# A change to a kernel

A Trainium2 kernel in Tile for eight cores. Each change is traced through the code before it is run; then its result is given, and at the end why.

## The inputs

From the reference program:

~~~python
kernel_name = 'mk_prb_d1_jaxref_r8_355042'
~~~

The reference program's inputs, by name, type and shape, before any split over the cores:

~~~text
L0_attn_hidden_states: bfloat16 [4, 256, 256]
L0_attn_w_qkvz: bfloat16 [8192, 256]
L0_attn_w_ba: bfloat16 [64, 256]
L0_attn_conv_w: bfloat16 [6144, 1, 4]
L0_attn_A_log: bfloat16 [32]
L0_attn_dt_bias: bfloat16 [32]
L0_attn_norm_weight: bfloat16 [64]
L0_attn_w_out: bfloat16 [256, 2048]
L0_ffn_SU_ug: bfloat16 [256]
L0_ffn_SU_dp: bfloat16 [1024]
L0_ffn_Wscale_ug: bfloat16 [2048]
L0_ffn_Wscale_dp: bfloat16 [256]
L0_ffn_W_up: bfloat16 [1024, 256]
L0_ffn_W_gate: bfloat16 [1024, 256]
L0_ffn_W_down: bfloat16 [256, 1024]
~~~

## The kernel

This version passes the check below.

~~~python
import numpy as np
import ml_dtypes
import concourse.bass as bass
from concourse import mybir
BF = mybir.dt.bfloat16
F32 = mybir.dt.float32
I16 = mybir.dt.int16
AF = mybir.ActivationFunctionType
ALU = mybir.AluOpType
AX8 = ("core_a", "core_b", "hbm")
def input_shard_spec():
    return {
        "L0_attn_w_qkvz": (AX8, None),
        "L0_attn_w_ba": (AX8, None),
        "L0_attn_A_log": (AX8,),
        "L0_attn_dt_bias": (AX8,),
        "L0_attn_w_out": (None, AX8),
        "L0_ffn_W_up": (AX8, None),
        "L0_ffn_W_gate": (AX8, None),
        "L0_ffn_SU_dp": (AX8,),
    }
def _hadamard(n):
    h = np.ones((1, 1))
    while h.shape[0] < n:
        h = np.block([[h, h], [h, -h]])
    return h
def _consts():
    bf = ml_dtypes.bfloat16
    p = np.arange(128)
    s = np.arange(8)
    r32 = p % 32
    ident = np.eye(128)
    id8c = (p[:, None] % 8 == s[None, :]) * 1.0
    m7 = np.tile((s == 7) * 1.0, (128, 1))
    ex = np.repeat((r32[:, None] // 8 == np.arange(4)[None, :]) * 1.0, 8, 1)
    up = ex * np.tile((s[None, :] > p[:, None] % 8) * -1.0, (1, 4))
    lv8 = np.repeat((r32[:, None] // 8 == 2 * np.arange(2)[None, :]) * 1.0, 8, 1)
    lv16 = np.tile(((r32 < 16) * 1.0)[:, None], (1, 16))
    blk2 = np.kron(np.eye(2), np.ones((64, 1)))
    id32 = np.tile(np.eye(32), (4, 1))
    small = np.concatenate([id8c, m7, ex, up, lv8, lv16, id32, blk2, np.zeros((128, 6))], 1)
    blk64 = np.kron(np.eye(2), np.ones((64, 64))) / 64.0
    triu = (p[:, None] <= p[None, :]) * 1.0
    c1 = np.concatenate([ident, small, triu], 1).astype(bf)
    causal = np.where(p[:, None] <= p[None, :], 0.0, -30000.0)
    rsel = np.stack([(p[:, None] == 8 * (p[None, :] // 8) + i) * 1.0 for i in range(1, 7)], 1).reshape(128, -1)
    c2 = np.concatenate([np.tile(causal, (1, 4)), rsel, _hadamard(128), blk64, ident / 8.0], 1).astype(bf)
    selg = np.zeros((64, 8, 128))
    selc = np.zeros((64, 2, 4, 128))
    sel2 = np.zeros((64, 2, 128))
    for u in range(8):
        for k in range(3):
            selg[k * 8 + u, u, :] = 1.0
            selc[32 + k * 8 + u, u // 4, u % 4, :] = 1.0
    for pr in range(2):
        for hh in range(2):
            for k in range(3):
                sel2[k * 8 + 4 + pr * 2 + hh, pr, hh * 64 : hh * 64 + 64] = 1.0
    cs = np.concatenate([selg.reshape(64, -1), selc.reshape(64, -1), sel2.reshape(64, -1)], 1).astype(bf)
    h8 = _hadamard(8).astype(np.float32)
    return c1, c2, cs, h8
def kernel(tc, ins, outs):
    nc = tc.nc
    c1_np, c2_np, cs_np, h8_np = _consts()
    d_c1 = nc.inline_tensor(c1_np, "c_one")
    d_c2 = nc.inline_tensor(c2_np, "c_two")
    d_cs = nc.inline_tensor(cs_np, "c_sel")
    d_h8 = nc.inline_tensor(h8_np, "c_h8")
    V, S, G, T, SY = nc.vector, nc.scalar, nc.gpsimd, nc.tensor, nc.sync
    x_d = ins["L0_attn_hidden_states"]
    with (
        nc.allow_low_precision(reason="bf16 operands, fp32 accumulation"),
        tc.sbuf_pool(name="cst", bufs=1) as cst,
        tc.sbuf_pool(name="wk", bufs=2) as wk,
        tc.sbuf_pool(name="w8", bufs=6) as w8,
        tc.psum_pool(name="psf", bufs=2) as ppf,
        tc.psum_pool(name="ps0", bufs=3) as pp0,
        tc.psum_pool(name="ps1", bufs=3) as pp1,
    ):
        def ps(name, shape=(128, 512), dt=F32, hf=None):
            pool = ppf if hf is None else (pp0, pp1)[hf]
            return pool.tile(list(shape), dt, name=name, tag="ps")
        def sb(name, shape, dt=BF):
            return cst.tile(list(shape), dt, name=name)
        xt = sb("xt", [128, 8, 256])
        xv = x_d[:].rearrange("a s h -> (a s) h").rearrange("(n p) h -> p n h", p=128)
        c1 = sb("c1", c1_np.shape)
        for i in range(4):
            SY.dma_start(out=xt[:, 2 * i : 2 * i + 2, :], in_=xv[:, 2 * i : 2 * i + 2, :])
        SY.dma_start(out=c1[:], in_=d_c1[:])
        W = sb("W", [128, 2, 4, 256])
        wv = ins["L0_attn_w_qkvz"][:].rearrange("(pr hh t d) i -> hh d pr t i", pr=2, hh=2, t=4)
        for hh in range(2):
            for pr in range(2):
                SY.dma_start(out=W[64 * hh : 64 * hh + 64, pr], in_=wv[hh, :, pr])
        S.preload_act_table_set("natural_log_exp_and_others")
        ident = c1[:, 0:128]
        o = 128
        id8c, m7 = c1[:, o : o + 8], c1[:, o + 8 : o + 16]
        mex = c1[:, o + 16 : o + 48].rearrange("p (q s) -> p q s", q=4)
        mup = c1[:, o + 48 : o + 80].rearrange("p (q s) -> p q s", q=4)
        mlv = [c1[:, o + 80 : o + 96].bitcast(I16), c1[:, o + 96 : o + 112].bitcast(I16)]
        id32 = c1[:, o + 112 : o + 144]
        blk2 = c1[:, o + 144 : o + 146]
        triub = c1[:, o + 152 : o + 280]
        wba = sb("wba", [8, 256])
        SY.dma_start(out=wba[:], in_=ins["L0_attn_w_ba"][:])
        pid = SY.partition_id()
        cw = sb("cw", [128, 3, 2, 4])
        cwv = ins["L0_attn_conv_w"][:].rearrange("(ty n) o k -> ty n (o k)", ty=3)
        for ty in (1, 0, 2):
            SY.dma_start(
                out=cw[:, ty], in_=cwv[ty, bass.ds(pid * 256, 256), :].rearrange("(pr p) k -> p pr k", p=128)
            )
        adt = sb("adt", [128, 2, 4])
        SY.dma_start(out=adt[:, 0, :], in_=ins["L0_attn_A_log"][:].unsqueeze(0).broadcast_to([128, 4]))
        SY.dma_start(out=adt[:, 1, :], in_=ins["L0_attn_dt_bias"][:].unsqueeze(0).broadcast_to([128, 4]))
        cs = sb("cs", cs_np.shape[:0] + (64, cs_np.shape[1]))
        SY.dma_start(out=cs[:], in_=d_cs[:])
        selg = cs[:, 0:1024].rearrange("p (u n) -> p u n", u=8)
        selc = cs[:, 1024:2048].rearrange("p (c n) -> p c n", c=2)
        sel2 = cs[:, 2048:2304].rearrange("p (r n) -> p r n", r=2)
        c2 = sb("c2", c2_np.shape)
        SY.dma_start(out=c2[:], in_=d_c2[:])
        causal = c2[:, 0:512]
        rsel = c2[:, 512:1280].rearrange("p (i n) -> p i n", i=6)
        had, blk64, id8 = c2[:, 1280:1408], c2[:, 1408:1536], c2[:, 1536:1664]
        xo = sb("xo", [128, 256])
        SY.dma_start(out=xo[:], in_=x_d[:].rearrange("a s h -> (a s) h")[bass.ds(pid * 128, 128), :])
        wug = sb("wug", [128, 2, 256])
        SY.dma_start(out=wug[:, 0, :], in_=ins["L0_ffn_W_up"][:])
        SY.dma_start(out=wug[:, 1, :], in_=ins["L0_ffn_W_gate"][:])
        wdn = sb("wdn", [128, 2, 1024])
        SY.dma_start(out=wdn[:], in_=ins["L0_ffn_W_down"][:].rearrange("(t p) i -> p t i", p=128))
        wo = sb("wo", [128, 2, 256])
        SY.dma_start(out=wo[:], in_=ins["L0_attn_w_out"][:].rearrange("(t p) i -> p t i", p=128))
        nw = sb("nw", [128, 1])
        for hh in range(2):
            SY.dma_start(out=nw[64 * hh : 64 * hh + 64, :], in_=ins["L0_attn_norm_weight"][:].unsqueeze(1))
        su = sb("su", [128, 2])
        SY.dma_start(out=su[:], in_=ins["L0_ffn_SU_ug"][:].rearrange("(t p) -> p t", p=128))
        sud = sb("sud", [128, 1])
        SY.dma_start(out=sud[:], in_=ins["L0_ffn_SU_dp"][:].unsqueeze(1))
        wsd = sb("wsd", [128, 256])
        SY.dma_start(out=wsd[:], in_=ins["L0_ffn_Wscale_dp"][:].unsqueeze(0).broadcast_to([128, 256]))
        wsg = sb("wsg", [128, 2])
        wsv = ins["L0_ffn_Wscale_ug"][:].rearrange("(g n) -> g n", g=2)
        for g in range(2):
            SY.dma_start(out=wsg[:, g : g + 1], in_=wsv[g, bass.ds(pid * 128, 128)].unsqueeze(1))
        h8 = sb("h8", [128, 8], F32)
        SY.dma_start(out=h8[:], in_=d_h8[bass.ds(pid, 1), :].broadcast_to([128, 8]))
        eps_ln = sb("eps_ln", [128, 1], F32)
        V.memset(eps_ln[:], 1e-5)
        eps_k = sb("eps_k", [128, 1], F32)
        V.memset(eps_k[:], 1e-6)
        eps_o = sb("eps_o", [128, 1], F32)
        V.memset(eps_o[:], 64e-12)
        P = sb("P", [128, 3, 2, 4, 260])
        V.memset(P[:].rearrange("p t r b s -> p (t r b) s")[:, :, 0:3], 0.0)
        SPL = sb("SPL", [128, 4, 64])
        V.memset(SPL[:], 0.0)
        st = sb("st", [128, 8, 6], F32)
        mv = sb("mv", [128, 8, 2], F32)
        rstd = sb("rstd", [128, 8], F32)
        nmr = sb("nmr", [128, 8], F32)
        xn = sb("xn", [128, 8, 256])
        xnT = sb("xnT", [128, 2, 1024])
        def bn(n):
            V.bn_stats(st[:, n, :], xt[:, n, :])
        def ln_rstd(h):
            for n in range(4 * h, 4 * h + 4):
                V.bn_aggr(mv[:, n, :], st[:, n, :])
            sl = slice(4 * h, 4 * h + 4)
            S.activation(rstd[:, sl], mv[:, sl, 1], AF.Ln, bias=eps_ln[:])
            S.activation(rstd[:, sl], rstd[:, sl], AF.Exp, scale=-0.5)
        def ln_apply(h):
            sl = slice(4 * h, 4 * h + 4)
            V.scalar_tensor_tensor(nmr[:, sl], mv[:, sl, 0], -1.0, rstd[:, sl], op0=ALU.mult, op1=ALU.mult)
            for n in range(4 * h, 4 * h + 4):
                if n % 2 == 0:
                    S.activation(
                        xn[:, n, :], xt[:, n, :], AF.Identity, bias=nmr[:, n : n + 1], scale=rstd[:, n : n + 1]
                    )
                else:
                    V.tensor_scalar(
                        xn[:, n, :], xt[:, n, :], mv[:, n, 0:1], rstd[:, n : n + 1], op0=ALU.subtract, op1=ALU.mult
                    )
        def ln_tr(h):
            pt = ps("pt", (128, 2, 512), BF, hf=h)
            for n in (1, 0, 3, 2):
                for k in range(2):
                    T.transpose(
                        pt[:, k, 128 * n : 128 * n + 128], xn[:, 4 * h + n, 128 * k : 128 * k + 128], ident
                    )
            V.tensor_copy(xnT[:, :, 512 * h : 512 * h + 512], pt[:])
        for n in range(4):
            bn(n)
        ln_rstd(0)
        bn(4)
        bn(5)
        ln_apply(0)
        bn(6)
        bn(7)
        ln_rstd(1)
        WT = sb("WT", [128, 2, 8, 128])
        for k in range(2):
            pt = ps("pw", (128, 8, 128), BF, hf=k)
            for i in range(8):
                T.transpose(pt[:, i, :], W[:, i // 4, i % 4, 128 * k : 128 * k + 128], ident)
            if k == 0:
                S.copy(WT[:, k], pt[:])
            else:
                V.tensor_copy(WT[:, k], pt[:])
        ln_tr(0)
        def wt(k, pr, ty):
            return WT[:, k, pr * 4 + ty, :]
        dg = sb("dg", [128, 3, 2, 4, 128])
        def diag(ty, eng):
            for pr in range(2):
                for t in range(4):
                    eng.tensor_scalar(dg[:, ty, pr, t, :], ident, cw[:, ty, pr, t : t + 1], None, op0=ALU.mult)
        diag(1, V)
        ln_apply(1)
        ln_tr(1)
        triu = sb("triu", [128, 128], F32)
        G.tensor_copy(triu[:], triub)
        wbT = sb("wbT", [128, 2, 8])
        pt = ps("pb", (128, 2, 8), BF)
        for k in range(2):
            T.transpose(pt[:, k, :], wba[:, 128 * k : 128 * k + 128], c1[0:8, 0:8])
        V.tensor_copy(wbT[:], pt[:])
        diag(2, G)
        hb = []
        for hf in range(2):
            d = dict(
                E=sb(f"E{hf}", [128, 16, 128]),
                BA=sb(f"BA{hf}", [128, 16, 2, 128]),
                Bx=sb(f"Bx{hf}", [128, 16, 128]),
                N64=sb(f"N64{hf}", [128, 16, 64]),
                Y6=sb(f"Y6{hf}", [128, 16, 64]),
                Y7=sb(f"Y7{hf}", [128, 16, 128]),
                TF=sb(f"TF{hf}", [128, 16, 128]),
                S1=sb(f"S1{hf}", [128, 2, 2, 128]),
                R=sb(f"R{hf}", [128, 2, 2, 4, 128]),
            )
            hb.append(d)
        def preset(hf):
            d = hb[hf]
            G.memset(d["N64"][0:32, :, 32:64], 0.0)
            G.memset(d["S1"][:].rearrange("p b r n -> p (b r n)").bitcast(F32), 0.0)
            G.memset(d["Bx"][:].rearrange("p u n -> p (u n)").bitcast(F32), 0.0)
            G.tensor_copy(d["Y6"][:, :, 32:64], id32.unsqueeze(1).broadcast_to([128, 16, 32]))
            G.tensor_copy(
                d["Y7"][64:128, :, 64:128], ident[64:128, 64:128].unsqueeze(1).broadcast_to([64, 16, 64])
            )
        X = sb("X", [128, 2, 8, 4], F32)
        X2 = sb("X2", [128, 2, 8, 4], F32)
        A4 = sb("A4", [128, 4], F32)
        g = sb("g", [128, 8, 4], F32)
        Gc = sb("Gc", [128, 32], F32)
        sG = sb("sG", [128, 32], F32)
        eG = sb("eG", [128, 32], F32)
        Gs = sb("Gs", [128, 4, 8], F32)
        def split3(dst, src, eng):
            for k in range(3):
                eng.tensor_copy(dst[:, :, 8 * k : 8 * k + 8], src)
                if k < 2:
                    eng.tensor_tensor(src, src, dst[:, :, 8 * k : 8 * k + 8], op=ALU.subtract)
        def gates():
            pb = ps("pba", (128, 8, 8))
            for n in range(8):
                for k in range(2):
                    T.matmul(
                        pb[:, n, :], lhsT=xnT[:, k, 128 * n : 128 * n + 128], rhs=wbT[:, k, :], start=k == 0, stop=k == 1
                    )
            S.activation(A4[:], adt[:, 0, :], AF.Exp)
            yield
            pbv = pb[:].rearrange("p n (h two) -> p two n h", two=2)
            V.tensor_tensor(X[:, 0], pbv[:, 1], adt[:, 1, :].unsqueeze(1).broadcast_to([128, 8, 4]), op=ALU.add)
            V.tensor_scalar(X[:, 1], pbv[:, 0], -1.0, None, op0=ALU.mult)
            V.scalar_tensor_tensor(X2[:], X[:], -1.0, X[:], op0=ALU.mult, op1=ALU.min)
            S.activation(X2[:], X2[:], AF.Exp)
            S.activation(X2[:], X2[:], AF.Ln, bias=1.0)
            yield
            V.scalar_tensor_tensor(X[:], X[:], 0.0, X2[:], op0=ALU.max, op1=ALU.add)
            V.tensor_tensor(g[:], X[:, 0], A4[:].unsqueeze(1).broadcast_to([128, 8, 4]), op=ALU.mult)
            V.tensor_scalar(g[:], g[:], -1.0, -104.0, op0=ALU.mult, op1=ALU.max)
            pg = ps("pg", (128, 32))
            T.matmul(pg[:], lhsT=triu[:], rhs=g[:].rearrange("p a b -> p (a b)"), start=True, stop=True)
            yield
            V.tensor_copy(Gc[:], pg[:])
            S.activation(eG[:], pg[:], AF.Exp)
            V.tensor_tensor(sG[:], Gc[:], X[:, 1].rearrange("p a b -> p (a b)"), op=ALU.add)
            split3(SPL[:, :, 0:24], Gc[:].rearrange("p (b u) -> p b u", b=4), G)
            yield
        kq = sb("kq", [128, 2, 4, 2, 2, 128])
        ksq = sb("ksq", [128, 2, 4, 256])
        qsq = sb("qsq", [128, 2, 4, 256])
        rki = sb("rki", [128, 32], F32)
        lk = sb("lk", [128, 32], F32)
        set6a, set0, set6b, pre6b = [], [], [], []
        def proj(hf, ty):
            ts = slice(512 * hf, 512 * hf + 512)
            b2 = slice(2 * hf, 2 * hf + 2)
            for pr in range(2):
                pj = ps("pj", hf=None if ty == 2 else hf)
                for k in range(2):
                    T.matmul(pj[:], lhsT=wt(k, pr, ty), rhs=xnT[:, k, ts], start=k == 0, stop=k == 1)
                (S.copy if pr == 0 or ty != 1 else V.tensor_copy)(
                    P[:, ty, pr, b2, 3:259], pj[:].rearrange("p (b s) -> p b s", b=2)
                )
        def conv(hf, ty):
            b2 = slice(2 * hf, 2 * hf + 2)
            for pr in range(2):
                pc = ps("pc", (128, 2, 256), hf=hf)
                for t in range(4):
                    T.matmul(
                        pc[:], lhsT=dg[:, ty, pr, t, :], rhs=P[:, ty, pr, b2, t : t + 256], start=t == 0, stop=t == 3
                    )
                dst = kq[:, pr, b2, :, 1 - ty, :]
                (S.copy if pr == 0 else V.tensor_copy)(dst, pc[:].rearrange("p b (c s) -> p b c s", c=2))
                if ty == 1:
                    sq = ksq[:, pr, b2, :].rearrange("p b (c s) -> p b c s", c=2)
                    V.tensor_tensor(sq, dst, dst, op=ALU.mult)
                else:
                    S.activation(qsq[:, pr, b2, :], pc[:], AF.Square, scale=0.064)
        def knorm(hf):
            pk = ps("pk", (128, 2, 2, 2, 2), hf=hf)
            for b in range(2):
                for c in range(2):
                    for pr in range(2):
                        T.matmul(
                            pk[:, b, c, pr, :],
                            lhsT=ksq[:, pr, 2 * hf + b, 128 * c : 128 * c + 128],
                            rhs=blk2,
                            start=True,
                            stop=True,
                        )
            us = slice(16 * hf, 16 * hf + 16)
            set6a.append(S.activation(lk[:, us], pk[:].rearrange("p b c r h -> p (b c r h)"), AF.Ln, bias=eps_k[:]))
            S.activation(rki[:, us], lk[:, us], AF.Exp, scale=0.5)
            V.scalar_tensor_tensor(lk[:, us], lk[:, us], -1.0, sG[:, us], op0=ALU.mult, op1=ALU.subtract)
            split3(SPL[:, 2 * hf : 2 * hf + 2, 32:56], lk[:, us].rearrange("p (b u) -> p b u", b=2), V)
        WF = sb("WF", [128, 2, 2, 128])
        WD = sb("WD", [128, 256])
        WO = sb("WO", [128, 2, 256])
        wsgh = sb("wsgh", [128, 1], F32)
        wsp = sb("wsp", [128, 1], F32)
        def ffn_weights():
            wsum = sb("wsum", [128, 2, 2, 128])
            for g_ in range(2):
                G.tensor_tensor(wsum[:, g_, 0, :], wug[:, g_, 0:128], wug[:, g_, 128:256], op=ALU.add)
                G.tensor_tensor(wsum[:, g_, 1, :], wug[:, g_, 0:128], wug[:, g_, 128:256], op=ALU.subtract)
            sg8 = sb("sg8", [128, 8, 128])
            for q in range(8):
                G.tensor_scalar(sg8[:, q, :], ident, h8[:, q : q + 1], None, op0=ALU.mult)
            yield
            pt = ps("pf", (128, 4, 128), BF)
            for i in range(4):
                T.transpose(pt[:, i, :], wsum[:, i // 2, i % 2, :], ident)
            wsT = sb("wsT", [128, 4, 128])
            S.copy(wsT[:], pt[:])
            yield
            pf = ps("pf2", (128, 2, 2, 128))
            for i in range(4):
                T.matmul(pf[:, i // 2, i % 2, :], lhsT=had, rhs=wsT[:, i, :], start=True, stop=True)
            for hf in range(2):
                V.tensor_scalar(
                    WF[:, :, hf, :], pf[:, :, hf, :], su[:, hf : hf + 1], 1.0 / 16.0, op0=ALU.mult, op1=ALU.mult
                )
            G.tensor_scalar(wsgh[:], wsg[:, 1:2], 0.5, None, op0=ALU.mult)
            G.tensor_tensor(wsp[:], wsgh[:], wsg[:, 0:1], op=ALU.mult)
            yield
            pd = ps("pd", (128, 256))
            for o_ in range(2):
                for q in range(8):
                    T.matmul(
                        pd[:, 128 * o_ : 128 * o_ + 128],
                        lhsT=wdn[:, o_, 128 * q : 128 * q + 128],
                        rhs=sg8[:, q, :],
                        start=q == 0,
                        stop=q == 7,
                    )
            wdc = sb("wdc", [128, 256])
            S.copy(wdc[:], pd[:])
            yield
            pd2 = ps("pd2", (128, 256))
            T.matmul(pd2[:], lhsT=had, rhs=wdc[:], start=True, stop=True)
            sud32 = sb("sud32", [128, 1], F32)
            G.tensor_scalar(sud32[:], sud[:], 1.0 / 32.0, None, op0=ALU.mult)
            V.scalar_tensor_tensor(WD[:], pd2[:], sud32[:], wsd[:], op0=ALU.mult, op1=ALU.mult)
            yield
            pt = ps("po", (128, 2, 2, 128), BF)
            for o_ in range(2):
                for k in range(2):
                    T.transpose(pt[:, k, o_, :], wo[:, o_, 128 * k : 128 * k + 128], ident)
            nw2 = sb("nw2", [128, 1], F32)
            G.tensor_scalar(nw2[:], nw[:], 0.5, None, op0=ALU.mult)
            S.activation(WO[:], pt[:].rearrange("p k o n -> p k (o n)"), AF.Copy, scale=nw2[:])
            yield
        th = sb("th", [128, 2, 1024])
        hT = sb("hT", [128, 1024])
        def zgate(hf):
            ts = slice(512 * hf, 512 * hf + 512)
            for pr in range(2):
                pz = ps("pz")
                for k in range(2):
                    T.matmul(pz[:], lhsT=wt(k, pr, 3), rhs=xnT[:, k, ts], start=k == 0, stop=k == 1)
                set0.append(S.activation(th[:, pr, ts], pz[:], AF.Tanh, scale=0.5))
                V.tensor_scalar(th[:, pr, ts], th[:, pr, ts], 1.0, None, op0=ALU.add)
                yield
        def ffn(hf):
            ts = slice(512 * hf, 512 * hf + 512)
            pgt = ps("pgt")
            for k in range(2):
                T.matmul(pgt[:], lhsT=WF[:, 1, k, :], rhs=xnT[:, k, ts], start=k == 0, stop=k == 1)
            tg = wk.tile([128, 512], BF, name="tg")
            set0.append(S.activation(tg[:], pgt[:], AF.Tanh, scale=wsgh[:]))
            tg2 = wk.tile([128, 512], BF, name="tg2", tag="pmb")
            V.scalar_tensor_tensor(tg2[:], tg[:], 1.0, pgt[:], op0=ALU.add, op1=ALU.mult)
            yield
            pu = ps("pu")
            for k in range(2):
                T.matmul(pu[:], lhsT=WF[:, 0, k, :], rhs=xnT[:, k, ts], start=k == 0, stop=k == 1)
            V.scalar_tensor_tensor(hT[:, ts], pu[:], wsp[:], tg2[:], op0=ALU.mult, op1=ALU.mult)
            if hf == 1:
                pre6b.append(S.preload_act_table_set("natural_log_exp_and_others"))
            yield
        Q4 = [slice(32 * q, 32 * q + 32) for q in range(4)]
        BD8 = sb("BD8", [128, 32, 8])
        RTs = [None, None]
        qes = [None, None]
        def u_(b, c, h):
            return b * 8 + c * 4 + h
        def attA(hf):
            d = hb[hf]
            E, BA, Bx = (d[n] for n in ("E", "BA", "Bx"))
            b0 = 2 * hf
            Eu = E[:].rearrange("p (b c r h) n -> p b c r h n", b=2, c=2, r=2)
            BAu = BA[:].rearrange("p (b c r h) k n -> p b c r h k n", b=2, c=2, r=2)
            pt = ps("prt", (64, 2, 128), BF, hf=hf)
            for b in range(2):
                T.transpose(pt[:, b, :], SPL[:, b0 + b, :], ident)
            RT = sb(f"RT{hf}", [64, 2, 128])
            V.tensor_copy(RT[:], pt[:])
            yield
            nBD = sb(f"nBD{hf}", [128, 16, 32])
            def blocks(b):
                uu = slice(8 * b, 8 * b + 8)
                for qs in Q4:
                    if b == 0:
                        S.copy(nBD[qs, uu], BA[qs, uu, 0, qs])
                    else:
                        V.tensor_copy(nBD[qs, uu], BA[qs, uu, 0, qs])
                nB4 = wk.tile([128, 8, 4, 8], BF, name="nB4")
                V.tensor_tensor(
                    nB4[:],
                    nBD[:, uu].rearrange("p u (q s) -> p u q s", q=4),
                    mup.unsqueeze(1).broadcast_to([128, 8, 4, 8]),
                    op=ALU.mult,
                )
                nB2 = wk.tile([128, 8, 2, 8], BF, name="nB2")
                V.tensor_tensor(nB2[:], nB4[:, :, 0:2], nB4[:, :, 2:4], op=ALU.add)
                V.tensor_tensor(
                    BD8[:, 16 * hf + uu.start : 16 * hf + uu.stop], nB2[:, :, 0], nB2[:, :, 1], op=ALU.add
                )
            for b in range(2):
                for c in range(2):
                    pe = ps("pe", (128, 4, 128), hf=hf)
                    pef = pe[:].rearrange("p u n -> p (u n)")
                    T.matmul(pef, lhsT=RT[:, b, :], rhs=selc[:, c, :], start=True, stop=False)
                    T.matmul(pef, lhsT=ident, rhs=causal, start=False, stop=False)
                    for h in range(4):
                        T.matmul(pe[:, h, :], lhsT=selg[:, 4 * c + h, :], rhs=RT[:, b, :], start=False, stop=h == 3)
                    S.activation(E[:, u_(b, c, 0) : u_(b, c, 0) + 4, :], pe[:], AF.Exp)
                    for hh in range(2):
                        pm = ps("pm", (128, 2, 2, 128), hf=hf)
                        hs = slice(64 * hh, 64 * hh + 64)
                        for pr in range(2):
                            T.matmul(
                                pm[:, pr].rearrange("p k n -> p (k n)"),
                                lhsT=kq[hs, pr, b0 + b, c, 0, :],
                                rhs=kq[hs, pr, b0 + b, c].rearrange("p k n -> p (k n)"),
                                start=True,
                                stop=True,
                            )
                        ev = Eu[:, b, c, :, hh].unsqueeze(2).broadcast_to([128, 2, 2, 128])
                        if hh == 1 and (b, c) != (1, 1):
                            pmb = wk.tile([128, 2, 2, 128], BF, name="pmb", tag="pmb")
                            S.copy(pmb[:], pm[:])
                            G.tensor_tensor(BAu[:, b, c, :, hh], pmb[:], ev, op=ALU.mult)
                        else:
                            V.tensor_tensor(BAu[:, b, c, :, hh], pm[:], ev, op=ALU.mult)
                        if hh == 0:
                            yield
                    if (b, c) == (1, 0):
                        blocks(0)
                    yield
            blocks(1)
            yield
            for qs in Q4:
                G.tensor_copy(Bx[qs, :, qs], nBD[qs])
            yield
            pq = ps("pq", (128, 2, 2, 128), hf=hf)
            for pr in range(2):
                T.matmul(pq[:, pr], lhsT=sel2[:, pr, :], rhs=RT[:], start=True, stop=True)
            qe = sb(f"qe{hf}", [128, 2, 2, 128])
            S.activation(qe[:], pq[:], AF.Exp)
            G.tensor_tensor(qe[:], qe[:], kq[:, :, b0 : b0 + 2, 1, 1, :], op=ALU.mult)
            qes[hf] = qe
            yield
        accs = [None, None]
        def elim(hf):
            bd = BD8[:, 16 * hf : 16 * hf + 16]
            acc = w8.tile([128, 16, 8], BF, name="acc")
            tmp = w8.tile([128, 16, 8], BF, name="tmp")
            V.tensor_tensor(
                tmp[:], bd[:, :, 7:8].broadcast_to([128, 16, 8]), m7.unsqueeze(1).broadcast_to([128, 16, 8]), op=ALU.mult
            )
            V.tensor_tensor(acc[:], tmp[:], id8c.unsqueeze(1).broadcast_to([128, 16, 8]), op=ALU.add)
            for i in range(6, 0, -1):
                p8 = ps("p8", (128, 16, 8), hf=hf)
                if i == 6:
                    T.matmul(p8[:], lhsT=rsel[:, i - 1, :], rhs=acc[:], start=True, stop=True)
                else:
                    T.matmul(p8[:], lhsT=rsel[:, i - 1, :], rhs=old[:], start=True, stop=False)
                    T.matmul(p8[:], lhsT=rsel[:, i - 1, :], rhs=tmp[:], start=False, stop=True)
                tmp = w8.tile([128, 16, 8], BF, name="tmp")
                V.tensor_tensor(tmp[:], p8[:], bd[:, :, i : i + 1].broadcast_to([128, 16, 8]), op=ALU.mult)
                old = acc
                acc = w8.tile([128, 16, 8], BF, name="acc")
                V.tensor_tensor(acc[:], old[:], tmp[:], op=ALU.add)
            accs[hf] = acc
        def attB(hf):
            d = hb[hf]
            E, BA, Bx, TF, N64, Y6, Y7, S1, R = (d[n] for n in ("E", "BA", "Bx", "TF", "N64", "Y6", "Y7", "S1", "R"))
            b0 = 2 * hf
            qe = qes[hf]
            TX = TF[:, :, 0:64]
            acc = accs[hf][:]
            TT = TX[:, :, 0:32]
            V.tensor_tensor(
                TT.rearrange("p u (q s) -> p u q s", q=4),
                acc.unsqueeze(2).broadcast_to([128, 16, 4, 8]),
                mex.unsqueeze(1).broadcast_to([128, 16, 4, 8]),
                op=ALU.mult,
            )
            yield
            for l in range(2):
                Tn = wk.tile([128, 16, 32], BF, name="Tn")
                V.transpose(Tn[:], TT)
                py = ps("py", (128, 16, 32), hf=hf)
                for u in range(16):
                    T.matmul(py[:, u, :], lhsT=Bx[:, u, :], rhs=Tn[:, u, :], start=True, stop=True)
                Y = wk.tile([128, 16, 32], BF, name="Y")
                S.mul(Y[:], py[:], -1.0)
                yield
                pl = ps("pl", (128, 16, 16), hf=hf)
                if l == 0:
                    cols = TT.rearrange("p u (g two s) -> p u g two s", g=2, two=2)[:, :, :, 1, :]
                    plv, mk = pl[:].rearrange("p u (g s) -> p u g s", g=2), mlv[0].rearrange("p (g s) -> p g s", g=2)
                    mk = mk.unsqueeze(1).broadcast_to([128, 16, 2, 8])
                else:
                    cols, plv, mk = TT[:, :, 16:32], pl[:], mlv[1].unsqueeze(1).broadcast_to([128, 16, 16])
                for u in range(16):
                    for qs in Q4:
                        T.matmul(plv[qs, u], lhsT=Y[qs, u, :], rhs=cols[qs, u], start=True, stop=True)
                V.copy_predicated(cols, mk, plv)
                yield
            V.transpose(N64[:, :, 0:32], TT)
            G.tensor_copy(N64[32:64, :, 32:64], N64[32:64, :, 0:32])
            py = ps("py", (128, 16, 32), hf=hf)
            for u in range(16):
                for p in range(2):
                    rs_ = slice(64 * p, 64 * p + 64)
                    e = Q4[2 * p]
                    T.matmul(py[rs_, u, :], lhsT=BA[e, u, 0, rs_], rhs=N64[e, u, 0:32], start=True, stop=True)
            S.mul(Y6[:, :, 0:32], py[:], -1.0)
            yield
            px = ps("px", (128, 16, 32), hf=hf)
            pn = ps("pn", (128, 16, 32), hf=hf)
            for u in range(16):
                T.matmul(pn[32:64, u, :], lhsT=TX[32:64, u, 0:32], rhs=Y6[32:64, u, 0:32], start=True, stop=True)
            for u in range(16):
                for p in range(2):
                    o_ = Q4[2 * p + 1]
                    T.matmul(
                        px[64 * p : 64 * p + 64, u, :], lhsT=Y6[o_, u, :], rhs=TX[o_, u, 0:32], start=True, stop=True
                    )
            S.copy(N64[32:64, :, 0:32], pn[32:64])
            V.tensor_copy(TX[:, :, 32:64], px[:])
            for p in range(2):
                G.memset(TX[Q4[2 * p + 1], :, 0:32], 0.0)
            yield
            for b in range(2):
                py = ps("py7", (128, 8, 64), hf=hf)
                for u in range(8):
                    T.matmul(
                        py[64:128, u, :],
                        lhsT=BA[0:64, 8 * b + u, 0, 64:128],
                        rhs=N64[0:64, 8 * b + u, :],
                        start=True,
                        stop=True,
                    )
                dst = Y7[64:128, 8 * b : 8 * b + 8, 0:64]
                if b == 0:
                    S.mul(dst, py[64:128], -1.0)
                else:
                    V.tensor_scalar(dst, py[64:128], -1.0, None, op0=ALU.mult)
            yield
            for b in range(2):
                px = ps("px7", (128, 8, 64), hf=hf)
                for u in range(8):
                    T.matmul(
                        px[:, u, :],
                        lhsT=Y7[64:128, 8 * b + u, :],
                        rhs=TX[64:128, 8 * b + u, :],
                        start=True,
                        stop=True,
                    )
                (S.copy if b == 0 else V.tensor_copy)(TF[:, 8 * b : 8 * b + 8, 64:128], px[:])
                G.memset(TF[64:128, 8 * b : 8 * b + 8, 0:64], 0.0)
            yield
            yield "solve"
            X0 = wk.tile([128, 2, 4, 64], BF, name="X0")
            X1 = wk.tile([128, 2, 4, 128], BF, name="X1")
            px0 = ps("px0", (128, 2, 4, 64), hf=hf)
            for b in range(2):
                px1 = ps("px1", (128, 4, 128), hf=hf)
                for h in range(4):
                    T.matmul(px0[:, b, h, :], lhsT=TF[:, u_(b, 0, h), :], rhs=R[:, b, 0, h, 0:64], start=True, stop=True)
                for h in range(4):
                    T.matmul(px1[:, h, :], lhsT=TF[:, u_(b, 1, h), :], rhs=R[:, b, 1, h, :], start=True, stop=True)
                (S.copy if b == 0 else V.tensor_copy)(X1[:, b], px1[:])
            S.copy(X0[:], px0[:])
            yield
            pS = ps("pS", (128, 2, 2, 64), hf=hf)
            pw = ps("pwa", (128, 2, 2, 128), hf=hf)
            Kd = d["Kd"]
            for hh in range(2):
                hs = slice(64 * hh, 64 * hh + 64)
                for b in range(2):
                    for pr in range(2):
                        h = 2 * pr + hh
                        T.matmul(pS[hs, b, pr, :], lhsT=Kd[:, b, h, :], rhs=X0[:, b, h, :], start=True, stop=True)
            for hh in range(2):
                hs = slice(64 * hh, 64 * hh + 64)
                for b in range(2):
                    for pr in range(2):
                        h = 2 * pr + hh
                        T.matmul(
                            pw[hs, pr, b, :], lhsT=X1[:, b, h, 64:128], rhs=BA[:, u_(b, 1, h), 1, :], start=True, stop=True
                        )
            S.copy(S1[0:64, :, :, 0:64], pS[0:64])
            V.tensor_copy(S1[64:128, :, :, 64:128], pS[64:128])
            V.tensor_tensor(qe[:], qe[:], pw[:], op=ALU.subtract)
            yield
            ons = []
            for b in range(2):
                po = ps("poT", (128, 2, 2, 128), hf=hf)
                for pr in range(2):
                    for hh in range(2):
                        hs = slice(64 * hh, 64 * hh + 64)
                        h = 2 * pr + hh
                        T.matmul(
                            po[hs, pr, 0, :], lhsT=X0[:, b, h, :], rhs=BA[:, u_(b, 0, h), 1, :], start=True, stop=True
                        )
                        T.matmul(
                            po[hs, pr, 1, :],
                            lhsT=X1[:, b, h, 0:64],
                            rhs=BA[:, u_(b, 1, h), 1, :],
                            start=True,
                            stop=False,
                        )
                    T.matmul(po[:, pr, 1, :], lhsT=S1[:, b, pr, :], rhs=qe[:, pr, b, :], start=False, stop=True)
                osq = wk.tile([128, 2, 256], BF, name="osq", tag="osq")
                S.activation(osq[:], po[:].rearrange("p r c n -> p r (c n)"), AF.Square)
                ons.append((po, osq))
            yield
            rss = []
            for b in range(2):
                po, osq = ons[b]
                pms = ps("pms", (128, 2, 256), hf=hf)
                T.matmul(pms[:], lhsT=blk64, rhs=osq[:], start=True, stop=False)
                T.matmul(pms[:], lhsT=blk64, rhs=qsq[:, :, b0 + b, :], start=False, stop=True)
                rs = wk.tile([128, 2, 256], F32, name="rs", tag="rs")
                set6b.append(S.activation(rs[:], pms[:], AF.Ln, bias=eps_o[:]))
                rsb = wk.tile([128, 2, 256], BF, name="rsb")
                set6b.append(S.activation(rsb[:], rs[:], AF.Exp, scale=-0.5))
                V.tensor_tensor(rsb[:], rsb[:], th[:, :, 256 * (b0 + b) : 256 * (b0 + b) + 256], op=ALU.mult)
                on = wk.tile([128, 2, 256], BF, name="on")
                V.tensor_tensor(on[:], po[:].rearrange("p r c n -> p r (c n)"), rsb[:], op=ALU.mult)
                rss.append(on)
                if b == 0:
                    yield
            yield
            for b in range(2):
                on = rss[b]
                pp_ = ps("pout", (128, 2, 256), hf=hf)
                for c in range(2):
                    n = 2 * (b0 + b) + c
                    T.matmul(pp_[:, c, :], lhsT=hT[:, 128 * n : 128 * n + 128], rhs=WD[:], start=True, stop=False)
                    for pr in range(2):
                        T.matmul(
                            pp_[:, c, :],
                            lhsT=on[:, pr, 128 * c : 128 * c + 128],
                            rhs=WO[:, pr, :],
                            start=False,
                            stop=pr == 1,
                        )
                (S.copy if b == 0 else V.tensor_copy)(
                    part[:, 2 * (b0 + b) : 2 * (b0 + b) + 2, :], pp_[:]
                )
        part = sb("part", [128, 8, 256])
        def comm():
            grp = [list(range(8))]
            rcv = sb("rcv", [128, 8, 256])
            with tc.collective(replica_groups=grp, shared_outs=[rcv[:]], sems=1) as cc:
                (r,) = cc.sems
                inc = cc.remote_dma_broadcast_einops(rcv[:], part[:], remote_sem=r, rearrange="R p S f -> S p R f")
                cc.wait_inc(r, inc, acquire=[rcv[:]])
            psum_ = ps("psm", (128, 256))
            T.matmul(psum_[:], lhsT=ident, rhs=xo[:], start=True, stop=False)
            for k in range(8):
                T.matmul(psum_[:], lhsT=ident, rhs=rcv[:, k, :], start=False, stop=k == 7)
            own = sb("own", [128, 256])
            V.tensor_copy(own[:], psum_[:])
            res = sb("res", [128, 8, 256])
            with tc.collective(replica_groups=grp, shared_outs=[res[:]], sems=1) as cc:
                (r,) = cc.sems
                inc = cc.remote_dma_broadcast_einops(res[:], own[:], remote_sem=r, repeat="R p f -> S p R f")
                cc.wait_inc(r, inc, acquire=[res[:]])
            for b in range(4):
                SY.dma_start(out=outs[0][b].rearrange("(c p) f -> p c f", p=128), in_=res[:, 2 * b : 2 * b + 2, :])
        def tok(hf):
            d = hb[hf]
            E, R = d["E"], d["R"]
            Kd = sb(f"Kd{hf}", [128, 2, 4, 64])
            d["Kd"] = Kd
            for b in range(2):
                pv = ps("pv", (128, 2, 2, 128))
                for c in range(2):
                    for pr in range(2):
                        for t in range(4):
                            T.matmul(
                                pv[:, c, pr, :],
                                lhsT=P[:, 2, pr, 2 * hf + b, 128 * c + t : 128 * c + t + 128],
                                rhs=dg[:, 2, pr, t, :],
                                start=t == 0,
                                stop=t == 3,
                            )
                    if c == 0:
                        yield
                n = 16 * hf + 8 * b
                vb = wk.tile([128, 2, 2, 128], BF, name="vb", tag="osq")
                S.copy(vb[:], pv[:])
                G.tensor_tensor(
                    R[:, b, :, :, 0:64],
                    vb[:].rearrange("p c r (h d) -> p c (r h) d", h=2),
                    rki[:, n : n + 8].rearrange("p (c h) -> p c h", c=2).unsqueeze(3).broadcast_to([128, 2, 4, 64]),
                    op=ALU.mult,
                )
                yield
            pk = ps("pkt", (128, 2, 2, 2, 128), BF)
            for c in range(2):
                for b in range(2):
                    for pr in range(2):
                        T.transpose(pk[:, c, b, pr, :], kq[:, pr, 2 * hf + b, c, 0, :], ident)
            Eu = E[:].rearrange("p (b c h) n -> p b c h n", b=2, c=2)
            kb = wk.tile([128, 2, 2, 2, 128], BF, name="kb", tag="rs")
            S.copy(kb[:], pk[:])
            pkv = kb[:].rearrange("p c b r (h d) -> p c b (r h) d", h=2)
            G.tensor_tensor(Kd[:], pkv[:, 0], Eu[:, :, 0, :, 127:128].broadcast_to([128, 2, 4, 64]), op=ALU.mult)
            eGv = eG[:].rearrange("p (b c h) -> p b c h", b=4, c=2)[:, 2 * hf : 2 * hf + 2, 1]
            G.tensor_tensor(
                R[:, :, 1, :, 64:128], pkv[:, 1], eGv.unsqueeze(3).broadcast_to([128, 2, 4, 64]), op=ALU.mult
            )
            yield
        def seq(*fs):
            for f in fs:
                r = f()
                if r is not None:
                    yield from r
                yield
        def run(*gens):
            gens = list(gens)
            while gens:
                for g_ in list(gens):
                    if next(g_, 1) == 1:
                        gens.remove(g_)
        def drain(g_, until=None):
            for m in g_:
                if until is not None and m == until:
                    return
        def qk(hf):
            proj(hf, 1)
            conv(hf, 1)
            if hf == 0:
                drain(gates())
            knorm(hf)
            if hf == 0:
                diag(0, V)
            proj(hf, 0)
            conv(hf, 0)
        qk(0)
        preset(0)
        drain(attA(0))
        elim(0)
        b0_ = attB(0)
        drain(b0_, "solve")
        qk(1)
        preset(1)
        drain(attA(1))
        elim(1)
        b1_ = attB(1)
        drain(b1_, "solve")
        for hf in range(2):
            proj(hf, 2)
            drain(tok(hf))
        drain(zgate(0))
        drain(zgate(1))
        drain(ffn_weights())
        drain(ffn(0))
        drain(ffn(1))
        drain(b0_)
        drain(b1_)
        comm()
        def dep(a, b):
            tc.add_manual_dep(
                a.ins,
                b.ins.name,
                mybir.DependencyInfo(mybir.DependencyClass.NoSync, mybir.DependencyReason.DATA),
                reason="activation table order",
            )
        for a in set0:
            for b_ in set6a:
                dep(a, b_)
        for b_ in set0:
            dep(pre6b[0], b_)
        for a in set6b:
            dep(a, pre6b[0])
~~~

## The check

Each version is built for the chip and then run in the instruction-level simulator with its race detector on. The run must end, and the outputs must be finite and agree with the reference within bounds. A version can fail by a data race, a semaphore race, a deadlock, NaN or inf, wrong values, a read of memory that it has not written, or a refusal by the build. The simulator fills memory that was never written with NaN and refuses most reads of bytes that still belong to an earlier tile. Tile gives a tile its slot at its first write; tiles of one tag take their slots in the order in which the code first writes them, while other ready work may be reordered; a deadlock over slots is found when the kernel is built. The race detector takes semaphore waits and drains, with what follows from them, as order. Queue order serves between TensorE's matmuls and transposes, except in the row-tile case below; on another engine it does not order a compute instruction's write after an earlier compute instruction's read, whatever the distance. It also counts as data races, when nothing orders them, two engines on one PSUM bank and 32-partition quadrant, reads included; two matmuls from different row tiles of one tiling mode into one bank and quadrant; and two Pool instructions in which different Q7 cores both read or both write the same 16 partitions, the cores being counted from each operand's start partition. A wait on an engine's compute instruction covers its earlier compute instructions. Most reads of SBUF or PSUM bytes last written under another tensor's name are refused, padding included.

## Change 1, to the kernel above

~~~diff
--- before.py
+++ after.py
@@ -44,19 +44,18 @@
     c1 = np.concatenate([ident, small, triu], 1).astype(bf)
     causal = np.where(p[:, None] <= p[None, :], 0.0, -30000.0)
     rsel = np.stack([(p[:, None] == 8 * (p[None, :] // 8) + i) * 1.0 for i in range(1, 7)], 1).reshape(128, -1)
-    c2 = np.concatenate([np.tile(causal, (1, 4)), rsel, _hadamard(128), blk64, ident / 8.0], 1).astype(bf)
-    selg = np.zeros((64, 8, 128))
-    selc = np.zeros((64, 2, 4, 128))
+    c2 = np.concatenate([np.tile(causal, (1, 4)), rsel, _hadamard(128), blk64], 1).astype(bf)
+    ug = np.zeros((64, 2, 2, 4, 128))
     sel2 = np.zeros((64, 2, 128))
     for u in range(8):
         for k in range(3):
-            selg[k * 8 + u, u, :] = 1.0
-            selc[32 + k * 8 + u, u // 4, u % 4, :] = 1.0
+            ug[k * 8 + u, 0, u // 4, u % 4, :] = 1.0
+            ug[32 + k * 8 + u, :, u // 4, u % 4, :] = 1.0
     for pr in range(2):
         for hh in range(2):
             for k in range(3):
                 sel2[k * 8 + 4 + pr * 2 + hh, pr, hh * 64 : hh * 64 + 64] = 1.0
-    cs = np.concatenate([selg.reshape(64, -1), selc.reshape(64, -1), sel2.reshape(64, -1)], 1).astype(bf)
+    cs = np.concatenate([ug.reshape(64, -1), sel2.reshape(64, -1)], 1).astype(bf)
     h8 = _hadamard(8).astype(np.float32)
     return c1, c2, cs, h8
 def kernel(tc, ins, outs):
@@ -117,14 +116,15 @@
         SY.dma_start(out=adt[:, 1, :], in_=ins["L0_attn_dt_bias"][:].unsqueeze(0).broadcast_to([128, 4]))
         cs = sb("cs", cs_np.shape[:0] + (64, cs_np.shape[1]))
         SY.dma_start(out=cs[:], in_=d_cs[:])
-        selg = cs[:, 0:1024].rearrange("p (u n) -> p u n", u=8)
-        selc = cs[:, 1024:2048].rearrange("p (c n) -> p c n", c=2)
+        um = sb("um", [32, 2, 4, 128])
+        RR = cs[:, 0:2048].rearrange("p (b c h n) -> p b c h n", b=2, c=2, h=4)
+        V.tensor_copy(um[:], RR[0:32, 0])
         sel2 = cs[:, 2048:2304].rearrange("p (r n) -> p r n", r=2)
         c2 = sb("c2", c2_np.shape)
         SY.dma_start(out=c2[:], in_=d_c2[:])
         causal = c2[:, 0:512]
         rsel = c2[:, 512:1280].rearrange("p (i n) -> p i n", i=6)
-        had, blk64, id8 = c2[:, 1280:1408], c2[:, 1408:1536], c2[:, 1536:1664]
+        had, blk64 = c2[:, 1280:1408], c2[:, 1408:1536]
         xo = sb("xo", [128, 256])
         SY.dma_start(out=xo[:], in_=x_d[:].rearrange("a s h -> (a s) h")[bass.ds(pid * 128, 128), :])
         wug = sb("wug", [128, 2, 256])
@@ -217,7 +217,7 @@
         dg = sb("dg", [128, 3, 2, 4, 128])
         def diag(ty, eng):
             for pr in range(2):
-                for t in range(4):
+                for t in range(4 if ty == 2 else 3):
                     eng.tensor_scalar(dg[:, ty, pr, t, :], ident, cw[:, ty, pr, t : t + 1], None, op0=ALU.mult)
         diag(1, V)
         ln_apply(1)
@@ -313,17 +313,25 @@
             b2 = slice(2 * hf, 2 * hf + 2)
             for pr in range(2):
                 pc = ps("pc", (128, 2, 256), hf=hf)
-                for t in range(4):
+                for t in range(3):
                     T.matmul(
-                        pc[:], lhsT=dg[:, ty, pr, t, :], rhs=P[:, ty, pr, b2, t : t + 256], start=t == 0, stop=t == 3
+                        pc[:], lhsT=dg[:, ty, pr, t, :], rhs=P[:, ty, pr, b2, t : t + 256], start=t == 0, stop=t == 2
                     )
                 dst = kq[:, pr, b2, :, 1 - ty, :]
-                (S.copy if pr == 0 else V.tensor_copy)(dst, pc[:].rearrange("p b (c s) -> p b c s", c=2))
+                V.scalar_tensor_tensor(
+                    dst,
+                    P[:, ty, pr, b2, 3:259].rearrange("p b (c s) -> p b c s", c=2),
+                    cw[:, ty, pr, 3:4],
+                    pc[:].rearrange("p b (c s) -> p b c s", c=2),
+                    op0=ALU.mult,
+                    op1=ALU.add,
+                )
                 if ty == 1:
                     sq = ksq[:, pr, b2, :].rearrange("p b (c s) -> p b c s", c=2)
                     V.tensor_tensor(sq, dst, dst, op=ALU.mult)
                 else:
-                    S.activation(qsq[:, pr, b2, :], pc[:], AF.Square, scale=0.064)
+                    sq = qsq[:, pr, b2, :].rearrange("p b (c s) -> p b c s", c=2)
+                    S.activation(sq, dst, AF.Square, scale=0.064)
         def knorm(hf):
             pk = ps("pk", (128, 2, 2, 2, 2), hf=hf)
             for b in range(2):
@@ -441,8 +449,18 @@
             pt = ps("prt", (64, 2, 128), BF, hf=hf)
             for b in range(2):
                 T.transpose(pt[:, b, :], SPL[:, b0 + b, :], ident)
-            RT = sb(f"RT{hf}", [64, 2, 128])
-            V.tensor_copy(RT[:], pt[:])
+            RT = sb(f"RT{hf}", [32, 2, 128])
+            V.tensor_copy(RT[:], pt[0:32])
+            RL = sb(f"RL{hf}", [64, 2, 128])
+            G.memset(RL[0:32], 1.0)
+            S.copy(RL[32:64], pt[32:64])
+            for b in range(2):
+                V.tensor_tensor(
+                    RR[0:32, b].rearrange("p c h n -> p (c h) n"),
+                    um[:].rearrange("p c h n -> p (c h) n"),
+                    RT[:, b, :].unsqueeze(1).broadcast_to([32, 8, 128]),
+                    op=ALU.mult,
+                )
             yield
             nBD = sb(f"nBD{hf}", [128, 16, 32])
             def blocks(b):
@@ -467,11 +485,8 @@
             for b in range(2):
                 for c in range(2):
                     pe = ps("pe", (128, 4, 128), hf=hf)
-                    pef = pe[:].rearrange("p u n -> p (u n)")
-                    T.matmul(pef, lhsT=RT[:, b, :], rhs=selc[:, c, :], start=True, stop=False)
-                    T.matmul(pef, lhsT=ident, rhs=causal, start=False, stop=False)
-                    for h in range(4):
-                        T.matmul(pe[:, h, :], lhsT=selg[:, 4 * c + h, :], rhs=RT[:, b, :], start=False, stop=h == 3)
+                    T.matmul(pe[:].rearrange("p u n -> p (u n)"), lhsT=ident, rhs=causal, start=True, stop=False)
+                    T.matmul(pe[:], lhsT=RL[:, b, :], rhs=RR[:, b, c], start=False, stop=True)
                     S.activation(E[:, u_(b, c, 0) : u_(b, c, 0) + 4, :], pe[:], AF.Exp)
                     for hh in range(2):
                         pm = ps("pm", (128, 2, 2, 128), hf=hf)
@@ -485,7 +500,7 @@
                                 stop=True,
                             )
                         ev = Eu[:, b, c, :, hh].unsqueeze(2).broadcast_to([128, 2, 2, 128])
-                        if hh == 1 and (b, c) != (1, 1):
+                        if hh == 1 and c == 0:
                             pmb = wk.tile([128, 2, 2, 128], BF, name="pmb", tag="pmb")
                             S.copy(pmb[:], pm[:])
                             G.tensor_tensor(BAu[:, b, c, :, hh], pmb[:], ev, op=ALU.mult)
@@ -503,7 +518,7 @@
             yield
             pq = ps("pq", (128, 2, 2, 128), hf=hf)
             for pr in range(2):
-                T.matmul(pq[:, pr], lhsT=sel2[:, pr, :], rhs=RT[:], start=True, stop=True)
+                T.matmul(pq[:, pr], lhsT=sel2[0:32, pr, :], rhs=RT[:], start=True, stop=True)
             qe = sb(f"qe{hf}", [128, 2, 2, 128])
             S.activation(qe[:], pq[:], AF.Exp)
             G.tensor_tensor(qe[:], qe[:], kq[:, :, b0 : b0 + 2, 1, 1, :], op=ALU.mult)
~~~

### Trace

1. The diff, hunk by hunk.
- `_consts`: `c2` loses its last 128 columns. `selg` and `selc` become `ug` (64, 2, 2, 4, 128); `cs` stays 2048+256 columns.
- Loading: new tile `um` [32,2,4,128], view `RR` of `cs`, a VectorE copy into `um`; `id8` goes.
- `diag`: three taps for types 0 and 1, four for type 2.
- `conv`: three matmuls per `pc`, the fourth tap by `V.scalar_tensor_tensor`; `qsq` is squared from `dst`.
- `attA` head: `RT` shrinks to 32 partitions, `RL` [64,2,128] is new, and `RR[0:32, b]` is rewritten.
- `attA` loop: `pe` gets two matmuls instead of six.
- The `pmb` route applies to `c == 0` only.
- `pq`: `sel2[0:32, pr, :]` against `RT`.

2. Removed names. `id8` had no reader (`id8c` is a separate slice of `c1`). `selg` and `selc` were read only in the replaced `pe` lines. `c2` slices end at 1536 = 512+768+128+128, the new width. Nothing dangles.

3. Does `ug` carry the old selection? Rows k*8+u (0..23) hold 1 at b=0, c=u//4, h=u%4. Rows 32..55 hold 1 there for both b. Rows 24..31 and 56..63 are zero. `V.tensor_copy(um[:], RR[0:32, 0])` takes the upper mask from b=0, where it exists, and precedes in program order every write to `RR`. The b=1 upper rows start as zero and are overwritten before use.

4. The `pe` sum, for output row m and column (h,n), b=0, c=0. Before: `selc` gave the sum over its selected rows among 32..55 of `RT[p,m]`, and `selg` the sum over its selected rows among 0..23 of `RT[p,n]`. Now `RL` rows 0..31 are 1.0 and `RR` rows 0..31 hold `um*RT[p,b,n]`, giving the second sum. `RL` rows 32..63 hold `pt[32:64]` and `RR` rows 32..63 the constant mask, giving the first. For u=7 (c=1, h=3), rows 7, 15, 23 and 39, 47, 55 are picked, as before. Multiplying bf16 by 1 or 0 is exact. `SPL` columns 24..31 and 56..63 come from the memset, so the padding rows are finite. Values agree.

5. Accumulation in `pe`. The causal matmul with `start=True` covers all 512 fp32 columns of the bank on 128 partitions; the `RL` matmul then adds. The Trainium skill's PSUM page says a matmul without `first_mm` adds where the bit is set, and the first matmul set every bit. K is 128, then 64: different tiling modes, not two row tiles of one mode. Output [128,4,128] matches `RR[:, b, c]` [64,4,128], N=512, one bank.

6. Is `RR` rewritten too early? hf=0 writes b=0 and b=1 after `um` is made; four `pe` matmuls read them. hf=1 overwrites the same bytes. These are VectorE writes after TensorE reads of one tile, `cs`, so the tracked WAR edge puts a semaphore wait on the hf=1 write. Columns 2048.. (`sel2`) are untouched. Waiting VectorE work needs only earlier matmuls, so no cycle forms.

7. `pt` (64,2,128) is read by VectorE at rows 0..31 and ScalarE at rows 32..63. These are different quadrants, and same-bank pairs of engines are serialized besides. The slot is released after both. `RL` is written by `G.memset(RL[0:32], 1.0)` and by ScalarE on disjoint rows; both precede the matmul by tracked edges. The memset starts at partition 0, so Q7 cores 0 and 1 write their own partitions. Each half has its own `RL0`/`RL1`.

8. `pq`: K=32 for both `lhsT` and `rhs`, M=128, and `sel2` rows 24..31 are zero. Both pr use row tile 0, so the bank sees one row tile. Dropped rows 32..63 of `sel2` were zero.

9. `conv`, hf=0, ty=1, pr=0: taps t=0,1,2 read P columns 0..257, with stop at t==2; the fourth tap is columns 3..258 times `cw[:, ty, pr, 3:4]`. `proj` wrote 3..258 and the memset 0..2. `dg[..., 3, :]` for types 0 and 1 is now unwritten; the only reader of tap 3 is `tok`, on type 2, where `4 if ty == 2 else 3` still fills it. No unwritten read.

10. Operand legality of the new `scalar_tensor_tensor`. One tensor input is in PSUM (`pc`), one in SBUF; all start at partition 0. The bf16 scalar is [128,1]; the Trainium skill's VectorE page allows a pointer scalar at its own dtype. Would three free dims be too many for this instruction's layout? The Trainium skill does not print that layout. Per operand the patterns fold to two: P is (260,2),(1,256); `kq` has b step 512 and c step 256, folding to (256,4),(1,128); `pc` is contiguous. How the builder folds them is not printed, so a small doubt remains.

11. `qsq` now squares the bf16 value of q. That is a relative error of about 2^-8 in a term of the norm, with the 0.064 scale kept. `sq` and `dst` both have shape [128,2,2,128]. The new order is STT, then ScalarE, by tracked dependency. Square joins no table-order list, as before.

12. `hh == 1 and c == 0`: (0,1) moves to the VectorE route, which reads `pm` and `ev` directly, as (1,1) did. `pmb` is allocated less often on its two slots, each released after its GpSimd read. No slot cycle.

13. Space: `um` adds 2048 bytes, two `RL` tiles 1024, `c2` loses 256: +2816. Before, in bytes: the 18 half-buffers 67584; `P` 12480; `xt`, `W`, `xn`, `xnT`, `WT`, `wdn` 24576; `kq`, `ksq`, `qsq` 16384; `part`, `rcv`, `res` 12288; `wk` 26112; `w8` 3072; `dg` 6144; `th`, `hT` 6144; `cs`, `c2`, `c1` 8768; the rest about 22200. Together about 205.8 thousand; with the change about 208.6 thousand, against about 212,800 (about 208 KiB). About 4 KB stay free.

14. Weighing. No fault was found. The riskiest new access is the reuse of `RR` inside `cs` across halves, closed by the tracked WAR edge on that tile; the residual doubt is the pattern depth of the new `scalar_tensor_tensor`. The forecast is that the version should pass.

Verdict before the run: it passes the check (chance of passing: 86 in 100).

### Result

The version passed the check.

## Why change 1 passed

A near version produced NaN or inf:

~~~text
concourse.bass_interp.WorkerFailure: Worker process crashed during simulation: 1 (exit code 1), 2 (exit code 1), 3 (exit code 1), 4 (exit code 1), 5 (exit code 1), 6 (exit code 1), 7 (exit code 1), 8 (exit code 1)
Worker 1 raised bass_rust.NonfiniteError: dt.float32@pe_429_set:[[512, 128], [1, 512]]_acted has 31783 nonfinite elements, 48.49700927734375%
(The other workers' errors are in this exception's `raised`, and on stderr.)
~~~

From that version to this one:

~~~diff
--- before.py
+++ after.py
@@ -43,6 +43,7 @@
     triu = (p[:, None] <= p[None, :]) * 1.0
     c1 = np.concatenate([ident, small, triu], 1).astype(bf)
+    causal = np.where(p[:, None] <= p[None, :], 0.0, -30000.0)
     rsel = np.stack([(p[:, None] == 8 * (p[None, :] // 8) + i) * 1.0 for i in range(1, 7)], 1).reshape(128, -1)
-    c2 = np.concatenate([rsel, _hadamard(128), blk64], 1).astype(bf)
+    c2 = np.concatenate([np.tile(causal, (1, 4)), rsel, _hadamard(128), blk64], 1).astype(bf)
     ug = np.zeros((64, 2, 2, 4, 128))
     sel2 = np.zeros((64, 2, 128))
@@ -122,6 +123,7 @@
         c2 = sb("c2", c2_np.shape)
         SY.dma_start(out=c2[:], in_=d_c2[:])
-        rsel = c2[:, 0:768].rearrange("p (i n) -> p i n", i=6)
-        had, blk64 = c2[:, 768:896], c2[:, 896:1024]
+        causal = c2[:, 0:512]
+        rsel = c2[:, 512:1280].rearrange("p (i n) -> p i n", i=6)
+        had, blk64 = c2[:, 1280:1408], c2[:, 1408:1536]
         xo = sb("xo", [128, 256])
         SY.dma_start(out=xo[:], in_=x_d[:].rearrange("a s h -> (a s) h")[bass.ds(pid * 128, 128), :])
@@ -484,10 +486,7 @@
                 for c in range(2):
                     pe = ps("pe", (128, 4, 128), hf=hf)
-                    T.matmul(pe[:], lhsT=RL[:, b, :], rhs=RR[:, b, c], start=True, stop=True)
-                    Ebc = E[:, u_(b, c, 0) : u_(b, c, 0) + 4, :]
-                    S.activation(Ebc, pe[:], AF.Exp)
-                    G.affine_select(
-                        Ebc, Ebc, pattern=[[0, 4], [1, 128]], compare_op=ALU.is_ge, fill=0.0, base=0, channel_multiplier=-1
-                    )
+                    T.matmul(pe[:].rearrange("p u n -> p (u n)"), lhsT=ident, rhs=causal, start=True, stop=False)
+                    T.matmul(pe[:], lhsT=RL[:, b, :], rhs=RR[:, b, c], start=False, stop=True)
+                    S.activation(E[:, u_(b, c, 0) : u_(b, c, 0) + 4, :], pe[:], AF.Exp)
                     for hh in range(2):
                         pm = ps("pm", (128, 2, 2, 128), hf=hf)
~~~

The easiest place to break is the Exp over `pe`. The `RL`/`RR` product puts G[n] minus G[m], plus terms of row m alone, into every cell, also where row m exceeds column n. G is a running sum of gates between -104 and 0, so there the difference is never negative and the exponent can pass fp32's Exp range.

What keeps it right is `lhsT=ident, rhs=causal, start=True, stop=False`, with the `RL` matmul adding onto it under `start=False`. -30000 rounds to -29952 in bf16, while 128 gates reach at most 13312 in magnitude, so a masked cell stays far below zero and Exp gives 0.

The near version left that matmul out, took Exp of the bare product and put 0.0 in afterwards with `G.affine_select`. Its message names `pe_429_set` and `_acted`, the activation's result before the fill: 31783 of 65536 elements. Four strict lower triangles hold 4 × 8128 = 32512. The unmasked cells get the same sums in the version that passed, so the overflow lay in the cells still to be masked, in nearly all of them.

The deciding rule comes from the check and the message: a non-finite result of an activation fails, even if a later instruction would replace it. Whether the later fill would have given right values on a chip is not run.

The trace in hindsight. The forecast was right. Steps 4 and 5 carry it: the selected sums agree, and the causal matmul opens the group that `RL` adds to. Step 5 treated `causal` only as the instruction that sets the written bits; the range of the exponent was never asked, and step 14 ranked the reuse of `RR` as the riskiest access, so the risk shown by the near run was closed only in passing. Recounted, step 13 holds: 205792 bytes with padding, plus 2816, leaves about 4,200 below about 212,800. The pass settles step 10's doubt about the pattern depth of `V.scalar_tensor_tensor` for the build, and the bf16 rounding of step 11 stayed within the bounds.

To carry over. When matmuls that feed an Exp are rebuilt, check that the additive mask still enters PSUM before the Exp, and bound the unmasked exponent: under this check, masking after the Exp is too late once a cell has overflowed.
